# A change to a kernel

A Trainium2 kernel in raw Bass. Each change is traced through the code before it is run; then its result is given, and at the end why.

## The inputs

The reference program's inputs, by name, type and shape:

~~~text
L0_attn_x: float32 [1, 1024, 256]
L0_attn_Wq: float32 [256, 256]
L0_attn_Wk: float32 [64, 256]
L0_attn_Wv: float32 [64, 256]
L0_attn_Wo: float32 [256, 256]
L0_ffn_w_gate: float32 [256, 8]
L0_ffn_w1: float32 [8, 256, 512]
L0_ffn_w3: float32 [8, 256, 512]
L0_ffn_w2: float32 [8, 512, 256]
L1_attn_in_proj_w: float32 [10272, 256]
L1_attn_conv_w: float32 [6144, 1, 4]
L1_attn_conv_b: float32 [6144]
L1_attn_dt_bias: float32 [32]
L1_attn_A_log: float32 [32]
L1_attn_D: float32 [32]
L1_attn_norm_w: float32 [4096]
L1_attn_out_proj_w: float32 [256, 4096]
L1_ffn_w_gate: float32 [256, 1024]
L1_ffn_w_up: float32 [256, 1024]
L1_ffn_w_down: float32 [1024, 256]
~~~

## The kernel

This version passes the check below. Parts that the changes do not touch are left out, as marked.

~~~python
from contextlib import ExitStack
import concourse.bass as bass
from concourse import mybir
F32 = mybir.dt.float32
F32R = mybir.dt.float32r
BF16 = mybir.dt.bfloat16
U32 = mybir.dt.uint32
I32 = mybir.dt.int32
ALU = mybir.AluOpType
ACT = mybir.ActivationFunctionType
AX_X = mybir.AxisListType.X
P = 128
D = 256
S = 1024
TT = S // P
KD = D // P
BANK = 512
# ... lines 18 to 21 left out
    def sb(self, name, shape, dt=F32):
        return self.ctx.enter_context(self.nc.sbuf_tensor(f"{self.prefix}_{name}", shape, dt))
    def ps(self, name, shape, dt=F32):
        return self.ctx.enter_context(self.nc.psum_tensor(f"{self.prefix}_{name}", shape, dt))
    def sem(self, name):
        self.sems.append(self.ctx.enter_context(self.nc.semaphore(f"{self.prefix}_{name}")))
        return self.sems[-1]
# ... lines 29 to 38 left out
def matmul3(nc, out, lhs, rhs, start, stop):
    (lhs_hi, lhs_lo), (rhs_hi, rhs_lo) = lhs, rhs
    nc.tensor.matmul(out, lhs_hi, rhs_hi, start=start, stop=False)
    nc.tensor.matmul(out, lhs_hi, rhs_lo, start=False, stop=False)
    return nc.tensor.matmul(out, lhs_lo, rhs_hi, start=False, stop=stop)
def f32(ap):
    return ap.bitcast(F32)
def token_stats(nc, stats, x, tiles):
    for t in tiles:
        last = nc.vector.bn_stats(stats[:, t, :], x[:, t, :])
    return last
class LayerNorm:
    def __init__(self, sp, stats, banks, keep_f32=True, parts=None):
# ... lines 52 to 57 left out
        self.xn = sp.sb("xn", [P, TT, D])
# ... lines 59 to 71 left out
    def vector(self, nc, x, before_low_parts=lambda: None):
        eng = nc.vector
        eng.memset(self.eps[:], LN_EPS).then_inc(self.eps_done, 1)
        for t in range(TT):
            eng.bn_aggr(self.mv[:, t, :], self.stats[:, t, :]).then_inc(self.mv_done, 1)
        for half in range(2):
            ts = self.tiles(half)
            eng.wait_ge(self.std_done, half + 1)
            eng.reciprocal(self.rstd[:, ts.start:ts.stop], self.std[:, ts.start:ts.stop]).then_inc(self.rstd_done, 1)
            eng.wait_ge(self.rstd_done, half + 1)
            for t in ts:
                eng.tensor_scalar(self.xn[:, t, :], x[:, t, :], self.mv[:, t, 0:1], self.rstd[:, t:t + 1],
                                  ALU.subtract, ALU.mult).then_inc(self.xn_done, 1)
        before_low_parts()
        for q in range(self.PAIRS):
            eng.wait_ge(self.hi_done, q + 1)
            cols = slice(2 * P * q, 2 * P * (q + 1))
            eng.tensor_tensor(self.lo[:, :, cols], self.banks[q][:, :].rearrange("p (k n) -> p k n", k=KD),
                              f32(self.hi[:, :, cols]), ALU.subtract).then_inc(self.lo_done, 1)
    def scalar(self, nc, before_copies=lambda: None):
        eng = nc.scalar
        for half in range(2):
            ts = slice(TT // 2 * half, TT // 2 * (half + 1))
            eng.wait_ge(self.mv_done, ts.stop)
            eng.wait_ge(self.eps_done, 1)
            eng.activation(self.std[:, ts], self.mv[:, ts, 1], ACT.Sqrt, bias=self.eps[:]).then_inc(self.std_done, 1)
        before_copies()
        for q in range(self.PAIRS):
            eng.wait_ge(self.turned, q + 1)
            cols = slice(2 * P * q, 2 * P * (q + 1))
            bank = self.banks[q][:, :].rearrange("p (k n) -> p k n", k=KD)
            if self.xnT is not None:
                eng.copy(self.xnT[:, :, cols], bank)
            eng.copy(self.hi[:, :, cols], bank).then_inc(self.hi_done, 1)
    def tensor(self, nc, ident):
        eng = nc.tensor
        for q in range(self.PAIRS):
            eng.wait_ge(self.xn_done, 2 * (q + 1))
            for k in range(KD):
                for t in range(2):
                    last = eng.transpose(self.banks[q][:, (2 * k + t) * P:(2 * k + t + 1) * P],
                                         self.xn[:, 2 * q + t, k * P:(k + 1) * P], ident)
            last.then_inc(self.turned, 1)
    def ready(self, eng, tokens=S):
        eng.wait_ge(self.lo_done, -(-tokens // (2 * P)))
    def parts(self, k, cols):
        return self.hi[:, k, cols], self.lo[:, k, cols]
EXPERTS = 8
INNER = 512
KI = INNER // P
# ... lines 122 to 128 left out
def moe_layer(nc, xres, stats, ident, route, w_gate, w1, w3, w2, rows, sums, pool_dma, tag):
    with ExitStack() as ctx:
        sp = Space(nc, ctx, tag)
# ... lines 132 to 135 left out
        xn = sp.sb("xn", [P, TT, D])
        xnT = sp.sb("xnT", [P, KD, S])
        wg = sp.sb("w_gate", [P, KD, EXPERTS])
        w_in = {n: sp.sb(f"w_{n}", [P, EXPERTS * KD, INNER]) for n in ("gate_up", "up")}
        w_dn = sp.sb("w_down", [P, EXPERTS * KI, D])
# ... lines 141 to 154 left out
        before = sp.sb("items_before", [P, EXPERTS])
# ... lines 156 to 169 left out
        xg = [sp.sb(f"x_rows{b}", [P, D]) for b in range(AHEAD)]
# ... lines 171 to 173 left out
        hT = [sp.sb(f"hT{b}", [P, KI, P]) for b in range(2)]
        y = [sp.sb(f"y{b}", [P, D]) for b in range(2)]
        gate_ps = [sp.ps(f"gate{b}", [P, BANK]) for b in range(2)]
        up_ps = [sp.ps(f"up{b}", [P, BANK]) for b in range(2)]
        xT_ps = sp.ps("xT", [P, BANK])
        hT_ps = sp.ps("hT", [P, KI, P])
        out_ps = [sp.ps(f"out{b}", [P, BANK]) for b in range(2)]
        turn_banks = [gate_ps[0], gate_ps[1], up_ps[0], up_ps[1]]
        logit_ps, rank_ps, total_ps, slot_ps = out_ps[0], out_ps[1], xT_ps, hT_ps
        names = ("wg_loaded", "sums_stored",
# ... lines 184 to 186 left out
                 "x_turned", "xT_done", "gate_done", "up_done", "silu_done", "h_done", "h_turned",
                 "hT_done", "out_done", "y_done")
# ... lines 189 to 195 left out
        def _(sync):
            sync.dma_start(wg[:], w_gate.rearrange("(k p) e -> p k e", p=P)).then_inc(q["wg_loaded"], 16)
            sync.dma_start(sums[0:S, :].rearrange("(t p) d -> p t d", p=P), xres).then_inc(q["sums_stored"], 16)
            for e in range(EXPERTS):
                for name, src in (("gate_up", w1), ("up", w3)):
                    sync.dma_start(w_in[name][:, e * KD:(e + 1) * KD, :], src[e].rearrange("(k p) n -> p k n", p=P)
                                   ).then_inc(expert_loaded[e], 16)
                sync.dma_start(w_dn[:, e * KI:(e + 1) * KI, :], w2[e].rearrange("(k p) n -> p k n", p=P)
# ... lines 204 to 238 left out
        def _(dve):
# ... lines 240 to 248 left out
            for half in range(2):
                ts = slice(TT // 2 * half, TT // 2 * (half + 1))
# ... lines 251 to 253 left out
                for t in range(ts.start, ts.stop):
                    nc.vector.tensor_scalar(xn[:, t, :], xres[:, t, :], mv[:, t, 0:1], rstd[:, t:t + 1],
                                            ALU.subtract, ALU.mult).then_inc(q["xn_done"], 1)
# ... lines 257 to 287 left out
            then(nc.vector.tensor_tensor(parts[:, :, 2], weight[:], f32(parts[:, :, 1]), ALU.subtract))
# ... lines 289 to 294 left out
            then(nc.vector.tensor_tensor(before[:], upto[:], count[:], ALU.subtract))
# ... lines 296 to 326 left out
            def product(i):
# ... lines 328 to 330 left out
                if i >= 2:
                    dve.wait_ge(q["h_turned"], i - 1)
                nc.vector.tensor_tensor(h[b][:], g[b][:], up_ps[b][:], ALU.mult).then_inc(q["h_done"], 1)
            def weigh(i):
# ... lines 335 to 340 left out
                nc.vector.tensor_scalar(y[b][:], out_ps[b][:, 0:D], slot_w[:, i:i + 1], None, ALU.mult).then_inc(q["y_done"], 1)
# ... lines 342 to 350 left out
        def _(act):
            for half in range(2):
                ts = slice(TT // 2 * half, TT // 2 * (half + 1))
# ... lines 354 to 356 left out
            for n in range(4):
                act.wait_ge(q["turned"], n + 1)
                nc.scalar.copy(xnT[:, :, 2 * P * n:2 * P * (n + 1)], turn_banks[n][:].rearrange("p (k n) -> p k n", k=KD)
# ... lines 360 to 365 left out
            def copy_x(i):
# ... lines 367 to 369 left out
                nc.scalar.copy(xT[i % 2][:], xT_ps[:, 0:D].rearrange("p (k n) -> p k n", k=KD)).then_inc(q["xT_done"], 1)
# ... lines 371 to 375 left out
            def copy_h(i):
                act.wait_ge(q["h_turned"], i + 1)
                if i >= 2:
                    act.wait_ge(q["out_done"], i - 1)
                nc.scalar.copy(hT[i % 2][:], hT_ps[:]).then_inc(q["hT_done"], 1)
# ... lines 381 to 389 left out
        def _(pe):
# ... lines 391 to 438 left out
            def gate(i, e):
# ... lines 440 to 443 left out
            def up(i, e):
                if i >= 2:
                    pe.wait_ge(q["h_done"], i - 1)
                project(i, e, "up", up_ps[i % 2], "up_done")
            def turn_h(i):
                pe.wait_ge(q["h_done"], i + 1)
                if i:
                    pe.wait_ge(q["hT_done"], i)
                else:
                    pe.wait_ge(q["slot_w_done"], 1)
                for k in range(KI):
                    last = nc.tensor.transpose(hT_ps[:, k, :], h[i % 2][:, k * P:(k + 1) * P], ident)
                last.then_inc(q["h_turned"], 1)
            def down(i, e):
                pe.wait_ge(q["hT_done"], i + 1)
                if i >= 2:
                    pe.wait_ge(q["y_done"], i - 1)
                for k in range(KI):
                    last = nc.tensor.matmul(out_ps[i % 2][:, 0:D].unsqueeze(1), hT[i % 2][:, k, :],
                                            w_dn[:, bass.ds(e * KI + k, 1), :], start=(k == 0), stop=(k == KI - 1))
# ... lines 464 to 469 left out
            for i in range(ITEMS):
                if i < EXPERTS:
                    pe.wait_ge(expert_loaded[i], 48)
                gate(i, e)
# ... lines 474 to 477 left out
                up(i, e)
# ... lines 479 to 488 left out
HD = D // HEADS
ROT = HD // 2
QKW = (HEADS + KV) * HD
QKVW = QKW + KV * HD
# ... lines 493 to 509 left out
def attention_layer(nc, xres, stats, ident, cos_t, sin_t, w_qkv, w_o, tag):
    with ExitStack() as ctx:
        sp = Space(nc, ctx, tag)
        cos = sp.sb("cos", [P, TT, ROT])
        sin = sp.sb("sin", [P, TT, ROT])
        w_raw = sp.sb("w_qkv", [P, KD, QKVW])
        w_hi = sp.sb("w_qkv_hi", [P, KD, QKVW], F32R)
        w_lo = sp.sb("w_qkv_lo", [P, KD, QKVW], F32R)
        wo_raw = sp.sb("w_o", [P, KD, D])
        wo_hi = sp.sb("w_o_hi", [P, KD, D], F32R)
        wo_lo = sp.sb("w_o_lo", [P, KD, D], F32R)
# ... lines 521 to 556 left out
        wh, wl = sp.sem("w_hi_done"), sp.sem("w_lo_done")
# ... lines 558 to 577 left out
        def groups(eng, body):
            body(0, 0)
            with eng.Fori(0, KV // 2 - 1) as i:
# ... lines 581 to 601 left out
        for k, job in enumerate(table):
            bank = free_from.index(min(free_from))
# ... lines 604 to 617 left out
        def half_cols(half):
            return slice(half * BANK, (half + 1) * BANK)
        @block.sync
        def _(sync):
            sync.dma_start(w_raw[:], w_qkv.rearrange("(k p) n -> p k n", p=P)).then_inc(w_in, 16)
# ... lines 623 to 631 left out
            def load_k(g, src, pieces, i, cols, done):
                for w in range(2):
                    for piece in pieces:
                        at = w * SPAN + piece * PAIR_ROWS + i * HD
                        sync.dma_start(f32(kz[g % 2][at:at + HD, i, cols]), f32(src[g * HD:(g + 1) * HD, cols])
                                       ).then_inc(done, 16)
            def load_q(g, src, pieces, cols, done):
                for w in range(2):
                    row = g % 4 * STACK + w * PAIR_ROWS
                    for piece in pieces:
                        at = w * SPAN + piece * PAIR_ROWS
                        sync.dma_start(f32(qs[g % 2][at:at + PAIR_ROWS, cols]), f32(src[row:row + PAIR_ROWS, g // 4, cols])
                                       ).then_inc(done, 16)
            def load_group(g):
# ... lines 646 to 653 left out
                for i in range(2):
                    load_k(g, kT_hi, (0, 1), i, slice(0, S), kz_in[b])
                    load_k(g, kT_lo, (3,), i, slice(0, S), kz_in[b])
                load_q(g, qT_hi, (0, 3), slice(0, S), q_in[b])
                load_q(g, qT_lo, (1,), slice(0, S), q_in[b])
# ... lines 659 to 697 left out
        def _(pool):
# ... lines 699 to 707 left out
            for n, half in enumerate((1, 0)):
# ... lines 709 to 711 left out
                nc.gpsimd.tensor_tensor(qT_lo[:, 1, cols], qT_raw[:, cols], f32(qT_hi[:, 1, cols]), ALU.subtract).then_inc(q1_lo, 1)
# ... lines 713 to 715 left out
            def split_max(g, b, half):
# ... lines 717 to 723 left out
                nc.gpsimd.tensor_tensor(parts[:, :, :, 1, :], top, parts[:, :, :, 0, :], ALU.subtract).then_inc(top_split, 1)
# ... lines 725 to 729 left out
            nc.gpsimd.tensor_tensor(wo_lo[:], wo_raw[:], f32(wo_hi[:]), ALU.subtract).then_inc(wl, 1)
# ... lines 731 to 744 left out
            for u in range(4):
                half, k = divmod(u, KD)
                rows, cols = slice(0, LAST_ROWS if k else P), half_cols(half)
# ... lines 748 to 751 left out
                nc.gpsimd.tensor_tensor(oT_lo[rows, k, cols], o_all[rows, k, cols], f32(oT_hi[rows, k, cols]), ALU.subtract
                                        ).then_inc(prod_lo, 1)
        @block.vector
        def _(dve):
            def split_weights():
                dve.wait_ge(wh, 1)
                nc.vector.tensor_tensor(w_lo[:], w_raw[:], f32(w_hi[:]), ALU.subtract).then_inc(wl, 1)
# ... lines 759 to 774 left out
            def turned_parts(half):
                rows, cols = slice(0, KV * HD), half_cols(half)
                dve.wait_ge(hi_done, 2 * half + 1)
                nc.vector.tensor_tensor(kT_lo[:, cols], k_bank[half][rows, :], f32(kT_hi[:, cols]), ALU.subtract).then_inc(lo_done, 1)
                dve.wait_ge(hi_done, 2 * half + 2)
                nc.vector.tensor_tensor(qT_lo[:, 0, cols], q_bank[half], f32(qT_hi[:, 0, cols]), ALU.subtract).then_inc(lo_done, 1)
# ... lines 781 to 795 left out
            def reciprocals(k, half):
                rows, cols = slice(0, LAST_ROWS if k else P), half_cols(half)
                dve.wait_ge(o_out[half], 16 * 2 * GQ * (KV - 1))
                nc.vector.reciprocal(o_sum[rows, k, cols], o_sum[rows, k, cols]).then_inc(rec_done, 1)
            def high_parts(k, half):
                rows, cols = slice(0, LAST_ROWS if k else P), half_cols(half)
# ... lines 802 to 811 left out
            def last_low(half):
                dve.wait_ge(f_hi, half + 1)
                nc.vector.tensor_tensor(oT_lo[LAST_ROWS:, 1, half_cols(half)], third_ps[LAST_ROWS:, :],
                                        f32(oT_hi[LAST_ROWS:, 1, half_cols(half)]), ALU.subtract).then_inc(f_lo, 1)
# ... lines 816 to 876 left out
        def _(act):
            def high_weights():
                act.wait_ge(w_in, 16)
                nc.scalar.copy(w_hi[:], w_raw[:]).then_inc(wh, 1)
            ln.scalar(nc, high_weights)
            def turned_high(half):
                rows, cols = slice(0, KV * HD), half_cols(half)
                act.wait_ge(turned, 3 * half + 1)
                nc.scalar.copy(kT_hi[:, cols], k_bank[half][rows, :]).then_inc(hi_done, 1)
                act.wait_ge(turned, 3 * half + 2)
                nc.scalar.copy(qT_hi[:, 0, cols], q_bank[half]).then_inc(hi_done, 1)
            def turned_late(half):
                cols = half_cols(half)
                act.wait_ge(turned, 3 * half + 3)
                nc.scalar.copy(qT_raw[:, cols], q1_bank[half]).then_inc(raw_done, 1)
                nc.scalar.copy(qT_hi[:, 1, cols], q1_bank[half]).then_inc(hi_done, 1)
            def load_first_q(src, pieces, w, half):
                for piece in pieces:
                    at, row = w * SPAN + piece * PAIR_ROWS, w * PAIR_ROWS
                    act.dma_start(f32(qs[0][at:at + PAIR_ROWS, half_cols(half)]), f32(src[row:row + PAIR_ROWS, 0, half_cols(half)])
                                  ).then_inc(q_first[half], 16)
            for t in range(TT):
                act.wait_ge(qkv_done, t + 1)
                nc.scalar.copy(v_all[:, t, :, 0:HD], st_ps[t % 2][:, 0, QKW:QKVW].rearrange("p (h r) -> p h r", r=HD)
# ... lines 901 to 920 left out
            nc.scalar.copy(wo_hi[:], wo_raw[:]).then_inc(wh, 1)
            def copy_o(g, half):
# ... lines 923 to 925 left out
                nc.scalar.copy(oT[half][:], o_ps[:]).then_inc(o_copied, 1)
# ... lines 927 to 933 left out
            def last_high(half):
                act.wait_ge(f_turned, half + 1)
                nc.scalar.copy(oT_hi[LAST_ROWS:, 1, half_cols(half)], third_ps[LAST_ROWS:, :]).then_inc(f_hi, 1)
# ... lines 937 to 951 left out
        def _(pe):
            ln.tensor(nc, ident)
            def turn_roped(t):
                half, cols = t // 4, slice(t % 4 * P, (t % 4 + 1) * P)
# ... lines 956 to 958 left out
                for dst, src in parts:
                    last = nc.tensor.transpose(dst, src, ident)
# ... lines 961 to 963 left out
            for t in range(TT):
# ... lines 965 to 967 left out
                for k in range(KD):
                    last = matmul3(nc, st_ps[t % 2][:, 0, 0:QKVW], ln.parts(k, slice(t * P, (t + 1) * P)),
                                   (w_hi[:, k, :], w_lo[:, k, :]), start=(k == 0), stop=(k == KD - 1))
# ... lines 971 to 993 left out
            def head_rows(j):
                return slice(j // 2 * SPAN, (j // 2 + 1) * SPAN)
# ... lines 996 to 1051 left out
            def project_final(p):
# ... lines 1053 to 1059 left out
                for t in range(2):
                    cols = slice((2 * p + t) * P, (2 * p + t + 1) * P)
                    for k in range(KD):
                        last = matmul3(nc, mx_ps[p % 2][:, t * D:(t + 1) * D], (oT_hi[:, k, cols], oT_lo[:, k, cols]),
                                       (wo_hi[:, k, :], wo_lo[:, k, :]), start=(k == 0), stop=(k == KD - 1))
                last.then_inc(f_done, 1)
            def body(g, b):
                first, last = edge(g)
                if not first:
                    for bank, (_, job) in list(held.items()):
                        held[bank] = (g - 1, job)
                for s in range(SLOTS):
                    todo = slot_jobs(s)
                    def jobs(count):
                        after = None
                        for kind, ahead, n in todo[:count]:
                            todo.pop(0)
                            if last and ahead > 0:
                                continue
                            take(bank_of[(kind, ahead, n)], g, (kind, ahead, n))
                            if kind == "chunk":
                                score_chunk(g + ahead, 1 - b if ahead else b, n)
                                after = n
                            else:
                                turn_max(g + ahead, n)
                        return after
                    scoresT(g, b, s, 0)
                    scoresT(g, b, s, 1, jobs(2))
                    jobs(1)
                    if s > 0:
                        values(g, b, s - 1)
                    elif not first:
                        values(g - 1, 1 - b, SLOTS - 1)
                    jobs(len(todo))
                    if last:
                        if s == KT_TILES + 1:
                            turn_o(0)
                        if s == KT_TILES + 2:
                            turn_final(0)
                        for p in range(2):
                            if s == FINAL_SLOTS[p]:
                                project_final(p)
            pe.wait_ge(v_done, TT)
            pe.wait_ge(rope_step, TT)
            for n in range(LEAD):
                if n == 2:
                    pe.wait_ge(lo_done, 2)
                if n == 4:
                    pe.wait_ge(lo_done, 4)
                if n == 5:
                    pe.wait_ge(hi_done, 5)
                if n == LEAD_MAX:
                    pe.wait_ge(hi_done, 6)
                    take(2, 0, ("max", 0, 0))
                    turn_max(0, 0)
                take(lead_bank(n), 0, ("chunk", 0, n))
                score_chunk(0, 0, n)
            for bank in range(3, 7):
                held.pop(bank)
            groups(pe, body)
            values(KV - 1, 1, SLOTS - 1)
            turn_o(1)
            turn_final(1)
            for p in range(2, 4):
                project_final(p)
FFN = 1024
KF = FFN // P
QUAD = FFN // 4
def sparse_ffn_layer(nc, xres, stats, ident, w_gate, w_up, w_down, tag, is_last=False):
    with ExitStack() as ctx:
        sp = Space(nc, ctx, tag)
        mv = sp.sb("mean_var", [P, TT, 2])
        std = sp.sb("std", [P, TT])
        rstd = sp.sb("rstd", [P, TT])
        eps = sp.sb("eps", [P, 1])
        xn = [sp.sb(f"xn{b}", [P, D]) for b in range(2)]
        xT_hi = [sp.sb(f"xT_hi{b}", [P, KD, P], F32R) for b in range(2)]
        xT_lo = [sp.sb(f"xT_lo{b}", [P, KD, P], F32R) for b in range(2)]
        src = {"gate": w_gate, "up": w_up}
        w_raw = {n: sp.sb(f"w_{n}", [P, KD, FFN]) for n in src}
# ... lines 1140 to 1145 stand in the diff
        c02_13 = sp.sb("c02_13", [P, 2, QUAD], BF16)
        c03_12 = sp.sb("c03_12", [P, 2, QUAD], BF16)
        c01_23 = sp.sb("c01_23", [P, 2, QUAD], BF16)
# ... lines 1149 to 1161 stand in the diff
        w_lo_done = {n: sp.sem(f"w_{n}_lo_done") for n in src}
        eps_done, mv_done, std_done, rstd_done = (sp.sem(n) for n in ("eps_done", "mv_done", "std_done", "rstd_done"))
# ... lines 1164 to 1170 stand in the diff
        LAST = TT - 1
        def by_place(w, c):
            return w[:].rearrange("p k (q w) -> p k w q", w=4)[:, :, 2 * c:2 * c + 2, :]
# ... lines 1174 to 1180 stand in the diff
            last.then_inc(w_lo_done[n], 1)
        @block.sync
        def _(sync):
            for n in ("gate", "up"):
                for k in range(KD):
                    sync.dma_start(w_raw[n][:, k, :], src[n][k * P:(k + 1) * P, :]).then_inc(loaded[n, k], 16)
            rows = w_down.rearrange("(b p w) n -> p w b n", p=P, w=4)
            for w in range(4):
# ... lines 1189 to 1197 stand in the diff
            for t in range(TT):
                nc.vector.bn_aggr(mv[:, t, :], stats[:, t, :]).then_inc(mv_done, 1)
            dve.wait_ge(std_done, 1)
            nc.vector.reciprocal(rstd[:], std[:]).then_inc(rstd_done, 1)
            dve.wait_ge(rstd_done, 1)
            def normalize(t):
                if t >= 2:
                    dve.wait_ge(x_turned, t - 1)
                nc.vector.tensor_scalar(xn[t % 2][:], xres[:, t, :], mv[:, t, 0:1], rstd[:, t:t + 1],
                                        ALU.subtract, ALU.mult).then_inc(xn_done, 1)
            def x_low(t):
                dve.wait_ge(x_hi_done, t + 1)
                nc.vector.tensor_tensor(xT_lo[t % 2][:], xT_ps[:], f32(xT_hi[t % 2][:]), ALU.subtract).then_inc(x_lo_done, 1)
            def product(t, c):
                dve.wait_ge(silu_done, 2 * t + c + 1)
                dve.wait_ge(up_done, 2 * t + c + 1)
                if c == 0 and t >= 2:
                    dve.wait_ge(h_turned, 2 * (t - 1))
                nc.vector.tensor_tensor(h[t % 2][:, 2 * c:2 * c + 2, :], g[c][:].rearrange("p (w q) -> p w q", w=2),
                                        up_ps[c][:].rearrange("p (w q) -> p w q", w=2), ALU.mult).then_inc(h_done, 1)
            def sparsify(t):
                a, hq = mag, h[t % 2]
                dve.wait_ge(mag_done, t + 1)
                nc.vector.tensor_tensor(c02_13[:], a[:, 0:2], a[:, 2:4], ALU.is_ge)
                nc.vector.tensor_tensor(c03_12[:, 0], a[:, 0], a[:, 3], ALU.is_ge)
                nc.vector.tensor_tensor(c03_12[:, 1], a[:, 1], a[:, 2], ALU.is_ge)
                nc.vector.tensor_tensor(c01_23[:], a[:, 0:4:2], a[:, 1:4:2], ALU.is_ge).then_inc(steps, 1)
                dve.wait_ge(steps, 3 * t + 1)
                nc.vector.tensor_tensor(wins[:], c02_13[:], c03_12[:], ALU.add)
                nc.vector.tensor_tensor(losses[:, 0], c02_13[:, 0], c03_12[:, 1], ALU.add)
                nc.vector.tensor_tensor(losses[:, 1], c03_12[:, 0], c02_13[:, 1], ALU.add).then_inc(steps, 1)
                dve.wait_ge(steps, 3 * t + 2)
                nc.vector.tensor_tensor(score[:, 0], wins[:, 0], c01_23[:, 0], ALU.add)
                nc.vector.tensor_tensor(score[:, 1], wins[:, 1], c01_23[:, 0], ALU.subtract)
                nc.vector.tensor_tensor(score[:, 2], losses[:, 0], c01_23[:, 1], ALU.subtract)
                nc.vector.tensor_tensor(score[:, 3], losses[:, 1], c01_23[:, 1], ALU.add).then_inc(steps, 1)
                dve.wait_ge(steps, 3 * t + 3)
                for w, (op, bound) in enumerate(((ALU.is_ge, 2.0), (ALU.is_ge, 1.0), (ALU.is_le, 0.0), (ALU.is_le, 1.0))):
                    last = nc.vector.scalar_tensor_tensor(hq[:, w], score[:, w], bound, hq[:, w], op, ALU.mult)
                last.then_inc(sparse, 1)
# ... lines 1238 to 1246 stand in the diff
                if t:
                    sparsify(t - 1)
                product(t, 0)
                if t < LAST:
                    x_low(t + 1)
                if t >= 2:
                    add(t - 2)
# ... lines 1254 to 1261 stand in the diff
            add(LAST)
            dve.wait_ge(added, TT)
            if not is_last:
                token_stats(nc, stats, xres, (LAST,))
# ... lines 1266 to 1272 stand in the diff
                    last = nc.scalar.copy(in_places(w_hi[n], c)[:, k], by_place(w_raw[n], c)[:, k])
                last.then_inc(w_hi_done, 1)
            act.wait_ge(mv_done, TT)
            act.wait_ge(eps_done, 1)
            nc.scalar.activation(std[:], mv[:, :, 1], ACT.Sqrt, bias=eps[:]).then_inc(std_done, 1)
            def x_high(t):
                act.wait_ge(x_turned, t + 1)
                nc.scalar.copy(xT_hi[t % 2][:], xT_ps[:]).then_inc(x_hi_done, 1)
            def turned(t):
                for c in range(2):
# ... lines 1283 to 1302 stand in the diff
                nc.scalar.activation(mag[:], h[t % 2][:], ACT.Abs).then_inc(mag_done, 1)
                if t:
                    turned(t - 1)
            turned(LAST)
        @block.tensor
        def _(pe):
            def turn_x(t):
                pe.wait_ge(xn_done, t + 1)
                if t:
                    pe.wait_ge(x_lo_done, t)
                for k in range(KD):
                    last = nc.tensor.transpose(xT_ps[:, k, :], xn[t % 2][:, k * P:(k + 1) * P], ident)
                last.then_inc(x_turned, 1)
            def ups(t, c):
                b = t % 2
                pe.wait_ge(x_lo_done, t + 1)
                if t:
                    pe.wait_ge(silu_done, 2 * t - 1 + c)
                    pe.wait_ge(h_done, 2 * t - 1 + c)
                for n, bank, done in (("gate", gate_ps[c], gate_done), ("up", up_ps[c], up_done)):
                    if t == 0:
                        pe.wait_ge(w_lo_done[n], c + 1)
                    for k in range(KD):
                        cols = slice(c * BANK, (c + 1) * BANK)
                        last = matmul3(nc, bank[:], (xT_hi[b][:, k, :], xT_lo[b][:, k, :]),
                                       (w_hi[n][:, k, cols], w_lo[n][:, k, cols]), start=(k == 0), stop=(k == KD - 1))
                    last.then_inc(done, 1)
# ... lines 1330 to 1336 stand in the diff
                        at = (4 * c + k) * P
                        last = nc.tensor.transpose(hT_ps[c][:, k, :], flat[:, at:at + P], ident)
# ... lines 1339 to 1351 stand in the diff
                ups(t, 0)
                if t < LAST:
                    turn_x(t + 1)
                if t >= 2:
                    down(t - 2)
                ups(t, 1)
                if t:
                    turn_h(t - 1)
            down(LAST - 1)
            turn_h(LAST)
            down(LAST)
HM = 32
PD = 128
NS_ = 128
G = 8
IN = HM * PD
TAPS = 4
CONV_TILES = (IN + 2 * G * NS_) // P
X0, B0, C0, DT0 = IN, 2 * IN, 2 * IN + G * NS_, 2 * IN + 2 * G * NS_
NORM_HEADS = IN // G // PD
NC = S // P
NORM_EPS = 1e-6
MASKED = -1e30
def conv_scalar(nc, out, ps, w, bias):
    return nc.scalar.activation(out, ps, ACT.Identity, bias=bias, scale=w(TAPS - 1))
def conv_tap(nc, out, ps, w, k):
    shift = TAPS - 1 - k
    return nc.vector.scalar_tensor_tensor(out[:, shift:], ps[:, :S - shift], w(k), out[:, shift:], ALU.mult, ALU.add)
def mamba_layer(nc, xres, stats, ident, triangle, mask, in_w, conv_w, conv_b, dt_bias, a_log, d_skip, norm_w, out_w, tag):
    with ExitStack() as ctx:
        sp = Space(nc, ctx, tag)
        keep = dict(
            xhi=sp.sb("xnT_hi", [P, KD, S], F32R), xlo=sp.sb("xnT_lo", [P, KD, S], F32R),
            cT=sp.sb("cT", [P, G, S - P]),
            b_tok=sp.sb("b_tok", [P, G, NC - 1, NS_]),
            cb=sp.sb("cb", [P, G, NC, P]),
            dt=sp.sb("dt", [P, NC, HM]), ncum=sp.sb("neg_cum", [P, NC, HM]),
            to_end=sp.sb("decay_to_end", [P, NC, HM]), chunk_decay=sp.sb("chunk_decay", [P, NC, HM]),
            cum_all=sp.sb("cum_all", [P, S]),
            w_conv=sp.sb("w_conv", [P, CONV_TILES, TAPS]), b_conv=sp.sb("b_conv", [P, CONV_TILES]),
            d_skip=sp.sb("d_skip", [P, HM]), norm_w=sp.sb("norm_w", [P, HM]),
            w_raw=sp.sb("w_in", [P, KD, 2, P]),
            w_hi=[sp.sb(f"w_in_hi{b}", [P, KD, 2, P], F32R) for b in range(2)],
            w_lo=[sp.sb(f"w_in_lo{b}", [P, KD, 2, P], F32R) for b in range(2)],
        )
        cums = nc.dram_tensor(f"{tag}_cums", (HM, S), F32).ap()
        prepare(nc, xres, stats, ident, triangle, in_w, conv_w, conv_b, dt_bias, a_log, d_skip, norm_w, cums, keep, tag + "_prep")
        scan_heads(nc, xres, stats, ident, in_w, out_w, cums, keep, tag + "_scan")
def prepare(nc, xres, stats, ident, triangle, in_w, conv_w, conv_b, dt_bias, a_log, d_skip, norm_w, cums, keep, tag):
    with ExitStack() as ctx:
        sp = Space(nc, ctx, tag)
        cT, b_tok, cb = keep["cT"], keep["b_tok"], keep["cb"]
        dt, ncum, w_conv, b_conv = keep["dt"], keep["ncum"], keep["w_conv"], keep["b_conv"]
        wdt = sp.sb("w_dt", [P, KD, HM])
        wdt_hi = sp.sb("w_dt_hi", [P, KD, HM], F32R)
        wdt_lo = sp.sb("w_dt_lo", [P, KD, HM], F32R)
        bias = sp.sb("dt_bias", [P, HM])
        alog = sp.sb("a_log", [P, HM])
        a = sp.sb("a", [P, HM])
        tri = sp.sb("triangle", [P, P])
        ones = sp.sb("ones", [P, P])
        z = sp.sb("z", [P, NC, HM])
        z2 = sp.sb("z2", [P, NC, HM])
        adt = sp.sb("a_dt", [P, NC, HM])
        total = sp.sb("total", [P, NC, HM])
        cum_tok = sp.sb("cum_tok", [P, NC, HM])
        cum_rows = sp.sb("cum_rows", [HM, S])
        w_raw = [sp.sb(f"w_bc{b}", [P, KD, 2, P]) for b in range(2)]
        w_hi = [sp.sb(f"w_bc_hi{b}", [P, KD, 2, P], F32R) for b in range(2)]
        w_lo = [sp.sb(f"w_bc_lo{b}", [P, KD, 2, P], F32R) for b in range(2)]
        pre = [sp.sb(f"conv{n}", [P, S]) for n in range(2)]
        bT = [sp.sb(f"bT{b}", [P, S]) for b in range(2)]
        cT_first = [sp.sb(f"cT_first{b}", [P, 1, P]) for b in range(2)]
        proj_ps = [sp.ps(f"proj{n}", [P, S]) for n in range(2)]
        turn_ps = [sp.ps(f"turn{n}", [P, 4, P]) for n in range(2)]
        cb_ps = [sp.ps(f"cb{n}", [P, 4, P]) for n in range(2)]
        ln = LayerNorm(sp, stats, [turn_ps_flat(t) for t in turn_ps + cb_ps], keep_f32=False, parts=(keep["xhi"], keep["xlo"]))
        small_in, wdt_in, wdt_split = sp.sem("small_in"), sp.sem("w_dt_in"), sp.sem("w_dt_split")
        w_in = [sp.sem(f"w_in{b}") for b in range(2)]
        w_hi_done, w_lo_done = sp.sem("w_hi_done"), sp.sem("w_lo_done")
# ... lines 1432 to 1444 left out
        def groups(eng, body):
            for g in range(3):
                body(g, g % 2)
            with eng.Fori(1, G // 2 - 1) as i:
# ... lines 1449 to 1452 left out
        def _(sync):
# ... lines 1454 to 1457 left out
            for dst, src in small:
                sync.dma_start(dst, src).then_inc(small_in, 16)
            def load(g, b):
                for n, col in enumerate((B0, C0)):
                    src = in_w[:, bass.ds(col + g * NS_, NS_)].rearrange("(k p) n -> p k n", p=P)
                    sync.dma_start(w_raw[b][:, :, n, :], src).then_inc(w_in[b], 16)
            load(0, 0)
            load(1, 1)
            load_head(sync, in_w, keep["w_raw"], 0, head_in)
            with sync.Fori(0, G // 2 - 1) as i:
                for b in range(2):
                    sync.wait_ge(w_lo_done, 2 * i + b + 1)
# ... lines 1470 to 1476 left out
        def _(pool):
            nc.gpsimd.memset(ones[:], 1.0).then_inc(consts, 1)
            pool.wait_ge(wdt_split, 1)
            nc.gpsimd.tensor_tensor(wdt_lo[:], wdt[:], f32(wdt_hi[:]), ALU.subtract).then_inc(wdt_split, 1)
            def low(g, b):
                pool.wait_ge(w_hi_done, g + 1)
                nc.gpsimd.tensor_tensor(w_lo[b][:], w_raw[b][:], f32(w_hi[b][:]), ALU.subtract).then_inc(w_lo_done, 1)
# ... lines 1484 to 1487 left out
            nc.gpsimd.tensor_tensor(keep["w_lo"][0][:], keep["w_raw"][:], f32(keep["w_hi"][0][:]),
                                    ALU.subtract).then_inc(head_split, 1)
# ... lines 1490 to 1534 left out
        def _(act):
            act.wait_ge(wdt_in, 16)
            nc.scalar.copy(wdt_hi[:], wdt[:]).then_inc(wdt_split, 1)
            def high(g, b):
# ... lines 1539 to 1541 left out
                nc.scalar.copy(w_hi[b][:], w_raw[b][:]).then_inc(w_hi_done, 1)
# ... lines 1543 to 1551 left out
            def decays():
# ... lines 1553 to 1555 left out
                for half in range(2):
                    act.wait_ge(cum_turned, half + 1)
                    nc.scalar.copy(cum_rows[:, half * BANK:(half + 1) * BANK],
# ... lines 1559 to 1575 left out
            def copy_b(g):
                for half in range(2):
                    act.wait_ge(b_turned, 2 * g + half + 1)
                    c = 4 - half
                    nc.scalar.copy(b_tok[:, bass.ds(g, 1), 4 * half:4 * half + c, :],
                                   turn_ps[half][:, 0:c, :].unsqueeze(1)).then_inc(b_copied, 1)
            def copy_cb(g):
                for half in range(2):
                    act.wait_ge(cb_mm, 2 * g + half + 1)
                    nc.scalar.copy(cb[:, bass.ds(g, 1), 4 * half:4 * half + 4, :], cb_ps[half][:].unsqueeze(1)).then_inc(cb_copied, 1)
# ... lines 1586 to 1605 left out
            nc.scalar.copy(keep["w_hi"][0][:], keep["w_raw"][:]).then_inc(head_split, 1)
# ... lines 1607 to 1609 left out
        def _(pe):
            ln.tensor(nc, ident)
            def project(g, b, n):
                pe.wait_ge(w_lo_done, g + 1)
                pe.wait_ge(tapped, 6 * g - 3 + 3 * n) if not edge(g)[0] else None
                for half in range(2):
                    cols = slice(half * BANK, (half + 1) * BANK)
                    if edge(g)[0]:
                        ln.ready(pe, cols.stop)
                    for k in range(KD):
                        last = matmul3(nc, proj_ps[n][:, cols], (w_hi[b][:, k, n, :], w_lo[b][:, k, n, :]),
# ... lines 1621 to 1644 left out
            def step_sizes():
                pe.wait_ge(wdt_split, 2)
                flat = cb_ps[0][:].rearrange("p c n -> p (c n)")
                for c in range(NC):
                    for k in range(KD):
                        last = matmul3(nc, flat[:, c * HM:(c + 1) * HM], ln.parts(k, slice(c * P, (c + 1) * P)),
# ... lines 1651 to 1683 left out
def load_head(sync, in_w, w_raw, n, loaded):
    for m, col in enumerate((X0, 0)):
        src = in_w[:, bass.ds(col + n * PD, PD)].rearrange("(k p) n -> p k n", p=P)
        sync.dma_start(w_raw[:, :, m, :], src).then_inc(loaded, 16)
def turn_ps_flat(t):
    return t[:].rearrange("p c n -> p (c n)")
def scan_heads(nc, xres, stats, ident, in_w, out_w, cums, keep, tag):
    with ExitStack() as ctx:
        sp = Space(nc, ctx, tag)
# ... lines 1693 to 1696 left out
        w_raw, w_hi, w_lo = keep["w_raw"], keep["w_hi"], keep["w_lo"]
        w_out = sp.sb("w_out", [P, NORM_HEADS, D])
        xs = [sp.sb(f"x{b}", [P, S]) for b in range(2)]
        gs = [sp.sb(f"gate{b}", [P, S]) for b in range(2)]
# ... lines 1701 to 1717 left out
        out_ps = [sp.ps(f"out{b}", [P, 2, D]) for b in range(2)]
        spare = [proj_ps[:, n * BANK:(n + 1) * BANK].rearrange("p (m d) -> p m d", m=2) for n in range(2)]
        tail_ps = [out_ps[0], out_ps[1], *spare]
        names = ("w_hi_done", "w_lo_done", "w_out_scaled", "consts", "x_projected", "first_tap", "tapped",
# ... lines 1722 to 1731 left out
        LAST = HM - 1
# ... lines 1733 to 1741 left out
        def heads(eng, body):
            for n in range(G):
                body(n, n, n // NORM_HEADS)
            with eng.Fori(1, HM // G - 1) as i:
# ... lines 1746 to 1750 left out
        def _(sync):
# ... lines 1752 to 1760 left out
            def load(n, b):
                if after(n, 2):
                    sync.wait_ge(q["w_lo_done"], n - 1)
                load_head(sync, in_w, w_raw, n, w_in[b])
            def load_out(gw):
                if after(gw, 1):
                    sync.wait_ge(q["out_mm"], PAIRS * gw)
                src = out_w[bass.ds(gw * NORM_HEADS * PD, NORM_HEADS * PD), :].rearrange("(j p) d -> p j d", p=P)
                sync.dma_start(w_out[:], src).then_inc(w_out_in, 16)
            def head(n, j):
                if after(n, 1):
                    load_cum(n)
                if not is_at(n, LAST):
# ... lines 1774 to 1792 left out
        def _(pool):
# ... lines 1794 to 1796 left out
            def low(n, b):
                pool.wait_ge(q["w_hi_done"], n)
                nc.gpsimd.tensor_tensor(w_lo[b][:], w_raw[:], f32(w_hi[b][:]), ALU.subtract).then_inc(q["w_lo_done"], 1)
# ... lines 1800 to 1810 left out
            def xend_of(n):
                if after(n, 1):
                    pool.wait_ge(q["state_mm"], n)
                for half in range(2):
                    cs = slice(4 * half, min(4 * half + 4, NC - 1))
# ... lines 1816 to 1824 left out
            def scale_out(gw):
                pool.wait_ge(w_out_in, 16 * (gw + 1))
                nc.gpsimd.tensor_tensor(w_out[:], w_out[:], norm_w[:, bass.ds(gw * NORM_HEADS, NORM_HEADS)]
                                        .unsqueeze(2).broadcast_to([P, NORM_HEADS, D]), ALU.mult).then_inc(q["w_out_scaled"], 1)
            def body(n, j, gw):
                if not (is_at(n, LAST) or is_at(n, LAST - 1)):
# ... lines 1831 to 1833 left out
                if not is_at(n, LAST):
                    cgrow_of(n + 1, (j + 1) % G)
                    if not is_at(n, LAST - 1):
# ... lines 1837 to 1847 left out
        def _(dve):
# ... lines 1849 to 1865 left out
            def weigh(n, g, half):
                cs = slice(4 * half, 4 * half + 4)
# ... lines 1868 to 1893 left out
            def copy_sums(gw):
# ... lines 1895 to 1897 left out
                nc.vector.tensor_copy(sums[:], out_ps[1][:, 0, 0:TT]).then_inc(q["sums_done"], 1)
# ... lines 1899 to 1902 left out
            def add_out(gw, p, out=None):
                out = out_ps[p % 2] if out is None else out
# ... lines 1905 to 1910 left out
            def body(n, j, gw):
                jn = j % NORM_HEADS
                more = not is_at(n, LAST)
# ... lines 1914 to 1946 left out
        def _(act):
            def high(n, b):
# ... lines 1949 to 1951 left out
                nc.scalar.copy(w_hi[b][:], w_raw[:]).then_inc(q["w_hi_done"], 1)
# ... lines 1953 to 1992 left out
            def ahead(n, j, gw, norm_of=None):
# ... lines 1994 to 1997 left out
                if after(n, 1) and not is_at(n, LAST):
# ... lines 1999 to 2003 left out
            def body(n, j, gw):
                if not is_at(n, LAST):
# ... lines 2006 to 2013 left out
        def _(pe):
            def project(n, j, m):
                b = j % 2
                if m == 0:
                    if after(n, 1):
                        pe.wait_ge(q["w_lo_done"], n)
# ... lines 2020 to 2023 left out
                for half in range(2):
                    cols = slice(half * BANK, (half + 1) * BANK)
                    for k in range(KD):
                        last = matmul3(nc, proj_ps[:, cols], (w_hi[b][:, k, m, :], w_lo[b][:, k, m, :]),
# ... lines 2028 to 2062 left out
            def norm_sums(gw):
# ... lines 2064 to 2066 left out
                for t in range(TT):
                    last = nc.tensor.matmul(out_ps[1][:, 0, t:t + 1], squares[:, t * P:(t + 1) * P], ones[:, 0:1],
                                            start=True, stop=True)
                last.then_inc(q["norm_mm"], 1)
            def project_out(gw, b, p, m, out=None):
# ... lines 2072 to 2080 left out
                out = out_ps[p % 2] if out is None else out
                cols = slice((2 * p + m) * P, (2 * p + m + 1) * P)
# ... lines 2083 to 2087 left out
            def body(n, j, gw):
                b, jn = (j // NORM_HEADS + 1) % 2, j % NORM_HEADS
                more = not is_at(n, LAST)
# ... lines 2091 to 2114 left out
def routing_tables(nc, keep, xres, ident, stats, x, ident_in, triangle, places):
# ... lines 2116 to 2118 left out
    route["dram"] = [[nc.dram_tensor(f"moe{n}_{what}", (ROWS, D), F32).ap() for what in ("rows", "sums")] for n in range(2)]
    with ExitStack() as ctx:
        sp = Space(nc, ctx, "main")
        eights = sp.sb("eights", [P, EXPERTS])
        upper_f = sp.sb("upper_f32", [P, P])
        zeros = sp.sb("zeros", [P, D])
# ... lines 2125 to 2127 left out
        loaded, upper_in, spare_rows = sp.sem("loaded"), sp.sem("upper_in"), sp.sem("spare_rows")
# ... lines 2129 to 2132 left out
        def _(sync):
            sync.dma_start(xres[:], x.rearrange("b (t p) d -> p (b t) d", p=P)).then_inc(loaded, 16)
            sync.dma_start(ident[:], ident_in).then_inc(loaded, 16)
            sync.dma_start(eights[:], places.partition_broadcast(P)).then_inc(loaded, 16)
# ... lines 2137 to 2141 left out
            sync.wait_ge(loaded, 48)
# ... lines 2143 to 2152 left out
        def _(dve):
# ... lines 2154 to 2159 left out
            dve.wait_ge(loaded, 48)
# ... lines 2161 to 2165 left out
def macaron_kernel(nc, x, out, ident_in, triangle, mask, places, cos_t, sin_t, moe_gate, moe_w1, moe_w3, moe_w2,
                   w_qkv, w_o, ffn_gate, ffn_up, ffn_down, in_w, conv_w, conv_b, dt_bias, a_log, d_skip, norm_w, out_w):
    with ExitStack() as ctx:
        sp = Space(nc, ctx, "main")
        xres = sp.sb("residual", [P, TT, D])
# ... lines 2171 to 2190 left out
def kernel(**inputs):
# ... lines 2192 to 2223 left out
    out = nc.dram_tensor("out_0", (1, S, D), F32, kind="ExternalOutput").ap()
# ... lines 2225 to 2228 left out
~~~

## The check

Each version is built for the chip and then run in the instruction-level simulator with its race detector on. The run must end, and the outputs must be finite and agree with the reference within bounds. A version can fail by a data race, a semaphore race, a deadlock, NaN or inf, wrong values, a read of memory that it has not written, or a refusal by the build. The simulator fills memory that was never written with NaN and refuses most reads of bytes that still belong to an earlier tile. The race detector takes semaphore waits and drains, with what follows from them, as order. Queue order serves between TensorE's matmuls and transposes, except in the row-tile case below; on another engine it does not order a compute instruction's write after an earlier compute instruction's read, whatever the distance. It also counts as data races, when nothing orders them, two engines on one PSUM bank and 32-partition quadrant, reads included; two matmuls from different row tiles of one tiling mode into one bank and quadrant; and two Pool instructions in which different Q7 cores both read or both write the same 16 partitions, the cores being counted from each operand's start partition. A wait on an engine's compute instruction covers its earlier compute instructions. Most reads of SBUF or PSUM bytes last written under another tensor's name are refused, padding included.

## Change 1, to the kernel above

~~~diff
--- before.py
+++ after.py
@@ -1140,6 +1140,8 @@
         w_hi = {n: sp.sb(f"w_{n}_hi", [P, KD, FFN], F32R) for n in src}
         w_lo = {n: sp.sb(f"w_{n}_lo", [P, KD, FFN], F32R) for n in src}
         w_dn = sp.sb("w_down", [P, KF, D])
+        w_dn_hi = sp.sb("w_down_hi", [P, KF, D], F32R)
+        w_dn_lo = sp.sb("w_down_lo", [P, KF, D], F32R)
         g = [sp.sb(f"silu{c}", [P, BANK]) for c in range(2)]
         h = [sp.sb(f"h{b}", [P, 4, QUAD]) for b in range(2)]
         mag = sp.sb("magnitude", [P, 4, QUAD])
@@ -1149,13 +1151,15 @@
         wins = sp.sb("wins", [P, 2, QUAD], BF16)
         losses = sp.sb("losses", [P, 2, QUAD], BF16)
         score = sp.sb("score", [P, 4, QUAD], BF16)
-        hT = sp.sb("hT", [P, KF, P])
+        hT_hi = sp.sb("hT_hi", [P, KF, P], F32R)
+        hT_lo = sp.sb("hT_lo", [P, KF, P], F32R)
         gate_ps = [sp.ps(f"gate{c}", [P, BANK]) for c in range(2)]
         up_ps = [sp.ps(f"up{c}", [P, BANK]) for c in range(2)]
         hT_ps = [sp.ps(f"hT{c}", [P, 4, P]) for c in range(2)]
         xT_ps = sp.ps("xT", [P, KD, P])
         out_ps = sp.ps("out", [P, D])
         w_parts = (("gate", 0), ("up", 0), ("gate", 1), ("up", 1))
+        first_hi_done = sp.sem("first_hi_done")
         loaded = {(n, k): sp.sem(f"{n}{k}_loaded") for n in src for k in range(KD)}
         down_loaded = sp.sem("down_loaded")
         w_hi_done = sp.sem("w_hi_done")
@@ -1164,7 +1168,8 @@
         xn_done, x_turned, x_hi_done, x_lo_done = (sp.sem(n) for n in ("xn_done", "x_turned", "x_hi_done", "x_lo_done"))
         gate_done, up_done, silu_done, h_done = (sp.sem(n) for n in ("gate_done", "up_done", "silu_done", "h_done"))
         mag_done, sparse, steps = sp.sem("mag_done"), sp.sem("sparse"), sp.sem("sparsify_steps")
-        h_turned, hT_done = sp.sem("h_turned"), sp.sem("hT_done")
+        h_turned, hT_hi_done, hT_lo_done = sp.sem("h_turned"), sp.sem("hT_hi_done"), sp.sem("hT_lo_done")
+        w_dn_hi_done, w_dn_lo_done = sp.sem("w_down_hi_done"), sp.sem("w_down_lo_done")
         out_done, added = sp.sem("out_done"), sp.sem("added")
         ctx.callback(sp.clear_sems)
         block = ctx.enter_context(nc.Block())
@@ -1174,7 +1179,10 @@
         def in_places(w, c):
             return w[:].rearrange("p k (w q) -> p k w q", w=4)[:, :, 2 * c:2 * c + 2, :]
         def split_low(eng, ops, n, c):
-            eng.wait_ge(w_hi_done, w_parts.index((n, c)) + 1)
+            if (n, c) == w_parts[0]:
+                eng.wait_ge(first_hi_done, 1)
+            else:
+                eng.wait_ge(w_hi_done, w_parts.index((n, c)))
             for k in range(KD):
                 last = ops.tensor_tensor(in_places(w_lo[n], c)[:, k], by_place(w_raw[n], c)[:, k],
                                          f32(in_places(w_hi[n], c)[:, k]), ALU.subtract)
@@ -1189,9 +1197,10 @@
                 sync.dma_start(w_dn[:, 2 * w:2 * w + 2, :], rows[:, w]).then_inc(down_loaded, 16)
         @block.gpsimd
         def _(pool):
-            for n, c in w_parts:
-                if n == "gate":
-                    split_low(pool, nc.gpsimd, n, c)
+            split_low(pool, nc.gpsimd, "gate", 1)
+            pool.wait_ge(down_loaded, 64)
+            pool.wait_ge(w_dn_hi_done, 1)
+            nc.gpsimd.tensor_tensor(w_dn_lo[:], w_dn[:], f32(w_dn_hi[:]), ALU.subtract).then_inc(w_dn_lo_done, 1)
         @block.vector
         def _(dve):
             nc.vector.memset(eps[:], LN_EPS).then_inc(eps_done, 1)
@@ -1238,9 +1247,18 @@
             def add(t):
                 dve.wait_ge(out_done, t + 1)
                 nc.vector.scalar_tensor_tensor(xres[:, t, :], out_ps[:], 0.5, xres[:, t, :], ALU.mult, ALU.add).then_inc(added, 1)
+            def h_low(t, c):
+                dve.wait_ge(hT_hi_done, 2 * t + c + 1)
+                own = slice(4 * c, 4 * c + 4)
+                nc.vector.tensor_tensor(hT_lo[:, own, :], hT_ps[c][:], f32(hT_hi[:, own, :]), ALU.subtract).then_inc(hT_lo_done, 1)
             normalize(0)
             normalize(1)
             x_low(0)
+            for k in range(KD):
+                dve.wait_ge(loaded["gate", k], 16)
+                last = nc.vector.tensor_copy(in_places(w_hi["gate"], 0)[:, k], by_place(w_raw["gate"], 0)[:, k])
+            last.then_inc(first_hi_done, 1)
+            split_low(dve, nc.vector, "gate", 0)
             split_low(dve, nc.vector, "up", 0)
             split_low(dve, nc.vector, "up", 1)
             for t in range(TT):
@@ -1254,8 +1272,13 @@
                 if t + 2 < TT:
                     normalize(t + 2)
                 product(t, 1)
+                if t:
+                    for c in range(2):
+                        h_low(t - 1, c)
             sparsify(LAST)
             add(LAST - 1)
+            for c in range(2):
+                h_low(LAST, c)
             if not is_last:
                 dve.wait_ge(added, LAST)
                 token_stats(nc, stats, xres, range(LAST))
@@ -1266,7 +1289,7 @@
         @block.scalar
         def _(act):
             def split(n, c):
-                if c == 0:
+                if (n, c) in (("up", 0), ("gate", 1)):
                     for k in range(KD):
                         act.wait_ge(loaded[n, k], 16)
                 for k in range(KD):
@@ -1283,20 +1306,23 @@
                     act.wait_ge(h_turned, 2 * t + c + 1)
                     if t:
                         act.wait_ge(out_done, t)
-                    nc.scalar.copy(hT[:, 4 * c:4 * c + 4, :], hT_ps[c][:]).then_inc(hT_done, 1)
+                    nc.scalar.copy(hT_hi[:, 4 * c:4 * c + 4, :], hT_ps[c][:]).then_inc(hT_hi_done, 1)
             def silu(t, c):
                 act.wait_ge(gate_done, 2 * t + c + 1)
                 if t:
                     act.wait_ge(h_done, 2 * t - 1 + c)
                 nc.scalar.activation(g[c][:], gate_ps[c][:], ACT.Silu).then_inc(silu_done, 1)
             x_high(0)
-            for n, c in w_parts:
+            for n, c in w_parts[1:]:
                 split(n, c)
             for t in range(TT):
                 silu(t, 0)
                 if t < LAST:
                     x_high(t + 1)
                 silu(t, 1)
+                if t == 0:
+                    act.wait_ge(down_loaded, 64)
+                    nc.scalar.copy(w_dn_hi[:], w_dn[:]).then_inc(w_dn_hi_done, 1)
                 act.wait_ge(h_done, 2 * t + 2)
                 if t:
                     act.wait_ge(sparse, t)
@@ -1330,7 +1356,7 @@
             def turn_h(t):
                 pe.wait_ge(sparse, t + 1)
                 if t:
-                    pe.wait_ge(hT_done, 2 * t)
+                    pe.wait_ge(hT_lo_done, 2 * t)
                 flat = h[t % 2][:].rearrange("p w q -> p (w q)")
                 for c in range(2):
                     for k in range(4):
@@ -1339,13 +1365,14 @@
                     last.then_inc(h_turned, 1)
             def down(t):
                 if t == 0:
-                    pe.wait_ge(down_loaded, 64)
+                    pe.wait_ge(w_dn_lo_done, 1)
                 else:
                     pe.wait_ge(added, t)
                 for k in range(KF):
                     if k % 4 == 0:
-                        pe.wait_ge(hT_done, 2 * t + k // 4 + 1)
-                    last = nc.tensor.matmul(out_ps[:], hT[:, k, :], w_dn[:, k, :], start=(k == 0), stop=(k == KF - 1))
+                        pe.wait_ge(hT_lo_done, 2 * t + k // 4 + 1)
+                    last = matmul3(nc, out_ps[:], (hT_hi[:, k, :], hT_lo[:, k, :]), (w_dn_hi[:, k, :], w_dn_lo[:, k, :]),
+                                   start=(k == 0), stop=(k == KF - 1))
                 last.then_inc(out_done, 1)
             turn_x(0)
             for t in range(TT):
~~~

### Trace

1. Hunks in order.
 - SBUF: `w_dn_hi`, `w_dn_lo` added, F32R [P, KF, D], 8 KiB per partition each.
 - `hT` (4 KiB) becomes `hT_hi` and `hT_lo` in F32R; semaphore `first_hi_done` is added.
 - `hT_done` becomes `hT_hi_done`, `hT_lo_done`; `w_dn_hi_done`, `w_dn_lo_done` are added.
 - `split_low`: ("gate",0) waits `first_hi_done`; the others wait `w_hi_done` at index, not index+1.
 - Pool: does only ("gate",1), then `w_dn_lo`.
 - DVE: adds `h_low`, the gate-0 high copy, and `split_low("gate", 0)`.
 - DVE loop: `h_low(t-1, c)` after `product(t, 1)`; `h_low(LAST, c)` after `add(LAST-1)`.
 - ACT: `split` runs over `w_parts[1:]` with a new load-wait test; `turned` writes `hT_hi`; `w_dn_hi` is copied at t=0.
 - PE: `turn_h` waits `hT_lo_done`; `down` waits `w_dn_lo_done` and uses `matmul3`.

2. Weight high parts. `w_parts = (("gate", 0), ("up", 0), ("gate", 1), ("up", 1))`. ACT now makes up0, gate1, up1, raising `w_hi_done` to 1, 2, 3. The waits `w_parts.index((n, c))` give up0→1, gate1→2, up1→3. These agree. `if (n, c) in (("up", 0), ("gate", 1))` waits for both k of up and then of gate before ACT's first read of each; up1 comes after up0 on the same queue with its wait taken. DVE waits `loaded["gate", k]` for k=0 and 1 before its copies. Two engines waiting at 16 on a semaphore that receives one increment of 16 is not ambiguous.

3. Gate 0 on DVE: each `tensor_copy` writes `in_places(w_hi["gate"], 0)[:, k]`, an F32R destination from an F32 source, the same conversion as ACT's copy. The operand has shape [P, 2, 256] through a rearranged view. Only the last copy increments; `split_low` waits `first_hi_done` 1, and the check lets that wait cover the k=0 copy. `c=0` covers the first 512 columns, `c=1` the other 512, so ACT's gate1 write is disjoint. Two SBUF inputs start at partition 0, the same quadrant.

4. `w_lo_done`: gate gets increments from DVE (c=0) and Pool (c=1). PE waits `w_lo_done["gate"]` at c+1. Previously Pool made both in order; now two different engines increment one semaphore. Can the wait at 1 be met by Pool's increment? Pool waits `w_hi_done` 2, which ACT raises after up0 and gate1. DVE runs gate0 high, gate0 low after `x_low(0)`. ACT starts the splits after `x_high(0)`, which precedes `x_low(0)`: `x_low` waits `x_hi_done`. ACT's chain is up0 (after the up loads), then gate1; Pool then computes. DVE's chain is x_low, two copies, two subtracts. No wait stands between DVE's gate0 low and Pool's gate1 low: Pool waits only on `w_hi_done`, ACT's splits wait on `loaded` alone, and neither waits on `first_hi_done` or `w_lo_done`.

5. Test the consequence. PE in `ups(0, 0)`: `pe.wait_ge(w_lo_done["gate"], 1)`, then reads `w_lo["gate"][:, k, 0:512]`. If Pool's increment lands first, the wait passes with DVE's subtract unfinished. Does another PE wait cover it? `ups(0,0)` runs the gate loop before the up loop, so the wait on `w_lo_done["up"]` comes after the gate matmuls. `x_lo_done` 1 comes before gate0 low on DVE, so it covers nothing of it. Hence PE's read of `w_lo["gate"]` columns 0:512 and `w_hi["gate"]` 0:512 is ordered only by a count that either engine can supply.

6. Is the semaphore one per n? `w_lo_done = {n: sp.sem(f"w_{n}_lo_done") for n in src}`, printed, and `last.then_inc(w_lo_done[n], 1)` closes `split_low` for both engines. So there is one semaphore for gate, with two producers. For up, both increments come from DVE in order, which is sound. At wait 2 both increments are needed, which is also sound; the fault is at wait 1.

7. Which kind is reported? The wait value 1 can be met by different increments, from engines that nothing orders. In timing, DVE very likely finishes first: ACT must make up0 and gate1 and then Pool subtracts, so on the simulated schedule the data may well be right. A detector that works by order sees that the wait at 1 does not determine the increment: a semaphore race. The data race on `w_lo` follows from the same gap.

8. `w_dn`: ACT waits `down_loaded` 64 (4 DMAs × 16), copies; Pool waits 64 and `w_dn_hi_done` 1, then subtracts all of `w_dn_lo`. PE's `w_dn_lo_done` 1 follows ACT's copy through Pool's wait. Deadlock? At t=0 ACT copies after `silu(0,1)`; PE's first `down(0)` is at t=2. No cycle.

9. `hT`: `turned(t)` writes `hT_hi` after `h_turned` 2t+c+1 and `out_done` t, so the earlier reads are done. `h_low` waits `hT_hi_done`, which orders the DVE read of `hT_ps[c]` after ACT's read of that bank. Its `hT_lo` write follows `out_done` t through ACT's wait. PE's `turn_h(t)` waits `hT_lo_done` 2t before overwriting `hT_ps`. One PSUM input in `h_low` is legal.

10. Deadlock check on `h_low(t-1)`, at the end of DVE iteration t: it needs `turned(t-1)`, on ACT after `mag(t)`, which needs `h_done` 2t+2 from `product(t,1)`, already issued, and `sparse` t from `sparsify(t-1)`, earlier. `turn_h(t-1)` on PE follows `ups(t,1)`, and for t≥2 `down(t-2)`, whose `hT_lo_done` 2(t-2)+2 came from `h_low(t-2)` in iteration t-1. `add(t-2)` follows in iteration t. At the tail, `add(LAST-1)` needs `down(LAST-1)`, which needs `h_low(LAST-1)`, made in the last iteration. `turned(LAST)` waits `out_done` LAST from `down(LAST-1)`. `h_low(LAST)` then feeds `down(LAST)`. No cycle.

11. Startup cycle: DVE `x_low(0)` needs `x_high(0)`, ACT's first item after the std activation. DVE gate0 then needs only loads. `silu(0,0)` needs PE `ups(0,0)`, after the splits. No cycle. Space grows by 20 KiB per partition; the total cannot be formed from what is printed.

12. Ranking: the strongest finding is `w_lo_done["gate"]` with DVE and Pool as unordered producers and a PE wait at 1 (steps 4 to 7). It holds by structure on every run and is met at the first gate matmuls. A plain data-race report on `w_lo` or `w_hi` is the second label for the same gap. The other accesses closed. The forecast is a failure by semaphore race.

Verdict before the run: it fails with a semaphore race (chance of passing: 6 in 100).

### Result

The version failed with a semaphore race.

~~~text
SemaphoreRace: Pool (I-10124) increments semaphore 144:ffn0_w_gate_lo_done from 1 to 2 and is not ordered after PE (I-10604)'s wait for it >= 1, which can be met by DVE (I-10152) (incremented it to 1) and also by this update: on hardware the wait may pass after either.
~~~

## Trying a fix

Steps 4 to 7 found this: Pool I-10124 is the gate 1 low part, DVE I-10152 the gate 0 one, PE I-10604 the wait at 1 on semaphore 144. Pool's increment must follow DVE's; one Pool wait supplies that without a second semaphore.

~~~diff
--- before.py
+++ after.py
@@ -1198,4 +1198,5 @@
         @block.gpsimd
         def _(pool):
+            pool.wait_ge(w_lo_done["gate"], 1)
             split_low(pool, nc.gpsimd, "gate", 1)
             pool.wait_ge(down_loaded, 64)
~~~

Pool's only increment of `w_lo_done["gate"]` now follows its wait, so DVE's must supply the first count, and PE's wait at 1 implies finished gate 0 parts. PE's wait at 2 still needs both. DVE reaches its increment through the loads, `x_low(0)` and its own copies, none of which need Pool, so no cycle arises. No tensor or semaphore is added. The remaining risk is a fault that the first report hid, in the down-projection split or the numerical bounds. Chance of passing: 91 in 100.

The patched version passed the check.

The run confirms that Pool's new wait for DVE's increment removes the race and brings in no deadlock; the patched version was not run on a chip. It cures the fault but adds more order than needed: Pool's gate 1 subtraction can no longer overlap DVE's gate 0 low part. One semaphore per part at `w_lo_done` would keep that overlap.

## Why change 1 failed

The check's rule: where all increments are equal, as here, an increment that a wait did not count is safe only when ordered after that wait, or after the increments that it counted. Pool's was ordered after neither. Before the change Pool made both gate parts in the order of `w_parts`, so the first increment always meant c = 0.

A chip could be harmed: the Trainium skill's page "Trainium Architecture — The Big Picture" says the engines run in parallel and synchronize only through semaphores. If Pool came first, PE could read columns 0 to 511 of `w_lo["gate"]`, and possibly of `w_hi["gate"]`, before DVE had written them. That order was not run, and DVE probably comes first, having less to wait for.

The trace in hindsight. Steps 4 to 6 decided it and hold: Pool's wait on `w_hi_done` at 2 is independent of DVE's gate 0 work, and the printed dictionary holds one semaphore per name. Step 7 rightly expected DVE first in the simulated order. Recounted: `w_parts.index` gives 1, 2, 3 for up 0, gate 1, up 1; `down_loaded` reaches 4 × 16 = 64; SBUF grows by 8 + 8 + 4 = 20 KiB.

The patched version leaves the `w_down`, `hT` and `h_low` code unchanged, so its pass bears out steps 8 to 11 in the simulator, including the space total that could not be formed. The data race named in steps 7 and 12 is the same gap; the patched version shows none.

To carry over. When a change moves one of several increments of a counting semaphore to another engine, check every wait below the full count: where the increments are equal, each one that such a wait does not count must be ordered after that wait or after the increments that it counts. A semaphore per part also serves.
